# Feature-interaction kernel: row buffer cut from eight slots to four, and dense columns moved by direct DRAM-to-DRAM copies per group

A Trainium2 kernel in raw Bass, reviewed for correctness before it was run.

## The reference

~~~python
import numpy as np
import jax
import jax.numpy as jnp
def _softmax(x, axis=-1):
    return jax.nn.softmax(x, axis=axis)
def _gelu(x):
    return jax.nn.gelu(x, approximate=True)
def _silu(x):
    return jax.nn.silu(x)
def _sigmoid(x):
    return jax.nn.sigmoid(x)
def _layernorm(x, axis=-1, eps=1e-5):
    m = jnp.mean(x, axis=axis, keepdims=True)
    v = jnp.var(x, axis=axis, keepdims=True)
    return (x - m) / jnp.sqrt(v + eps)
def _scatter_add(tgt, idx, src, axis=0):
    return tgt.at[idx].add(src)
def _segment_sum(src, seg, n):
    return jax.ops.segment_sum(src, seg, n)
kernel_name = 'mk_rec_standalone_d1_rec_a5d531'
def setup_inputs(seed: int = 0):
    np.random.seed(seed)
    _w = jnp.asarray
    def _rec_inputs():
        import jax
        import jax.numpy as jnp
        _rk = jax.random.key(seed)
        r_sparse_features = -7.97023e-05 + 0.9999 * jax.random.normal(jax.random.fold_in(_rk, 1), (16384, 3328), jnp.float32)
        r_dense_features = -0.000514642 + 1.00011 * jax.random.normal(jax.random.fold_in(_rk, 2), (16384, 128), jnp.float32)
        return r_sparse_features, r_dense_features
    r_sparse_features, r_dense_features = _rec_inputs()
    def _L0_rec_setup():
        import jax, jax.numpy as jnp
        import numpy as np
        NUM_FEATURES = 26
        EMB_DIM = 128
        BATCH = 16384
        DENSE_DIM = 128
        _IU, _JU = np.triu_indices(NUM_FEATURES, k=1)
        key = jax.random.key(seed)
        k1, k2 = jax.random.split(key)
        sparse_features = jax.random.normal(k1, (BATCH, NUM_FEATURES * EMB_DIM), dtype=jnp.float32)
        dense_features = jax.random.normal(k2, (BATCH, DENSE_DIM), dtype=jnp.float32)
        return {'sparse_features': sparse_features, 'dense_features': dense_features}
    _L0_rec_all = _L0_rec_setup()
    _L0_rec_in = {k: v for k, v in _L0_rec_all.items() if k in ()}
    del _L0_rec_all
    return {
        "r_sparse_features": r_sparse_features,
        "r_dense_features": r_dense_features,
    }
def reference(r_sparse_features, r_dense_features):
    import jax
    import jax.numpy as jnp
    def _L0_rec_ref(sparse_features, dense_features):
        import jax, jax.numpy as jnp
        import numpy as np
        NUM_FEATURES = 26
        EMB_DIM = 128
        BATCH = 16384
        DENSE_DIM = 128
        _IU, _JU = np.triu_indices(NUM_FEATURES, k=1)
        B = sparse_features.shape[0]
        emb = sparse_features.reshape(B, NUM_FEATURES, EMB_DIM)
        gram = jnp.einsum('bfd,bgd->bfg', emb, emb)
        interactions = gram[:, _IU, _JU]
        return jnp.concatenate([sparse_features, interactions, dense_features], axis=1)
    y = _L0_rec_ref(r_sparse_features, r_dense_features)
    return y
_drawn_inputs = setup_inputs
def setup_inputs(seed=0):
    import zlib
    import numpy as np
    out = dict(_drawn_inputs(seed))
    spreads = {}
    factors = {}
    for name, (base, spread) in spreads.items():
        noise = np.random.default_rng([zlib.crc32(name.encode()), seed]).standard_normal(out[name].shape)
        drawn = base * np.exp(spread * noise) if base else spread * noise
        out[name] = jnp.asarray(drawn.astype(out[name].dtype))
    for name, factor in factors.items():
        out[name] = (out[name] * factor).astype(out[name].dtype)
    return out
~~~

## The kernel before

This version passed the check below.

~~~python
from contextlib import ExitStack
import concourse.bass as bass
from concourse import mybir
F32 = mybir.dt.float32
ALU = mybir.AluOpType
P = 128
QUAD = 32
NQUAD = P // QUAD
SLOTS = 8
AHEAD = 6
TCHUNK = 8
GCHUNK = 8
BANK = 512
def interactions_kernel(nc, sparse, dense, out):
    batch, sparse_w = sparse.shape
    dense_w = dense.shape[1]
    D = P
    NF = sparse_w // D
    NL = NF - 1
    pairs = NF * NL // 2
    row_w = sparse_w + pairs + dense_w
    tiles = batch // P
    groups = tiles // SLOTS
    assert out.shape[1] == row_w and tiles % SLOTS == 0 and NF <= QUAD
    first_pair = [f * NL - f * (f - 1) // 2 for f in range(NL)]
    tchunks = [(f, min(TCHUNK, NF - f)) for f in range(0, NF, TCHUNK)]
    gchunks = QUAD // GCHUNK
    PER_BANK = GCHUNK // 2
    TC, GC = len(tchunks), gchunks
    assert TC % 2 == 0 and GC % 2 == 0
    sparse_t = sparse.rearrange("(t p) n -> t p n", p=P)
    out_t = out.rearrange("(t p) n -> t p n", p=P)
    dense_t = dense.rearrange("(t p) n -> t p n", p=P)
    with ExitStack() as ctx:
        def sb(name, shape):
            return ctx.enter_context(nc.sbuf_tensor(name, shape, F32))
        def ps(name):
            return ctx.enter_context(nc.psum_tensor(name, [P, 2, BANK], F32))
        def sem(name):
            return ctx.enter_context(nc.semaphore(name))
        row_buf = sb("row_buf", [P, SLOTS, row_w])
        emb_t = [sb(f"emb_t{i}", [P, QUAD, NQUAD, QUAD]) for i in range(2)]
        gram = [sb(f"gram{i}", [P, NL, QUAD]) for i in range(2)]
        gram_rows = [sb(f"gram_rows{i}", [P, NL, QUAD]) for i in range(2)]
        ident = sb("ident", [P, P])
        turned_ps = [ps(f"turned_ps{i}") for i in range(2)]
        gram_ps = [ps(f"gram_ps{i}") for i in range(2)]
        loaded = [sem(f"loaded{k}") for k in range(SLOTS)]
        dense_loaded = [sem(f"dense_loaded{k}") for k in range(SLOTS)]
        stored = [sem(f"stored{k}") for k in range(SLOTS)]
        packed = [sem(f"packed{i}") for i in range(2)]
        pack_begun = sem("pack_begun")
        dense_copied = sem("dense_copied")
        zeroed = sem("zeroed")
        ident_ready = sem("ident_ready")
        turned = sem("turned")
        gathered = [sem(f"gathered{i}") for i in range(2)]
        gram_done = [sem(f"gram_done{i}") for i in range(2)]
        gram_moved = [sem(f"gram_moved{i}") for i in range(2)]
        gram_read = [sem(f"gram_read{i}") for i in range(2)]
        block = ctx.enter_context(nc.Block())
        START = 1
        def earlier(g, u):
            return g * (SLOTS // 2) + u // 2
        @block.sync
        def _(sp):
            def load(g, u, first=False):
                g, u = g + u // SLOTS, u % SLOTS
                if not first:
                    sp.wait_ge(stored[u], 16 * g)
                sp.dma_start(row_buf[:, u, 0:sparse_w], sparse_t[g * SLOTS + u]).then_inc(loaded[u], 16)
                sp.dma_start(row_buf[:, u, sparse_w + pairs:], dense_t[g * SLOTS + u]).then_inc(dense_loaded[u], 16)
            def group(g, first=False, last=False):
                for u in range(SLOTS):
                    sp.wait_ge(packed[u % 2], START + earlier(g, u) + 1)
                    sp.wait_ge(dense_loaded[u], 16 * (g + 1))
                    sp.dma_start(out_t[g * SLOTS + u][:, 0:row_w], row_buf[:, u, :]).then_inc(stored[u], 16)
                    if not (first and u + AHEAD < SLOTS or last and u + AHEAD >= SLOTS):
                        load(g, u + AHEAD)
            for u in range(SLOTS):
                load(0, u, first=True)
            group(0, first=True)
            with sp.Fori(1, groups - 1) as g:
                group(g)
            group(groups - 1, last=True)
            for u in range(SLOTS):
                sp.wait_ge(stored[u], 16 * groups)
        @block.tensor
        def _(pe):
            def turn(g, u, c):
                g, u = g + u // SLOTS, u % SLOTS
                f0, nf = tchunks[c]
                if c == 0:
                    pe.wait_ge(loaded[u], 16 * (g + 1))
                pe.wait_ge(gathered[c % 2], START + (g * SLOTS + u) * (TC // 2) + c // 2)
                for j in range(nf):
                    f = f0 + j
                    at = turned_ps[c % 2][:, j // 4, (j % 4) * P:(j % 4 + 1) * P]
                    last = nc.tensor.transpose(at, row_buf[:, u, f * D:(f + 1) * D], ident[:, :])
                last.then_inc(turned, 1)
            def products(g, u, c):
                emb = emb_t[u % 2]
                if c == 0:
                    for b in range(2):
                        pe.wait_ge(gathered[b], START + (g * SLOTS + (u + 1)) * (TC // 2))
                pe.wait_ge(gram_moved[c % 2], START + (g * SLOTS + u) * (GC // 2) + c // 2)
                for j in range(GCHUNK):
                    q = c * GCHUNK + j
                    n = NQUAD * NL
                    at = gram_ps[c % 2][:, j // PER_BANK, (j % PER_BANK) * n:(j % PER_BANK + 1) * n]
                    last = nc.tensor.matmul(at, emb[:, q, :, :].rearrange("d i f -> d (i f)"), emb[:, q, :, 0:NL], start=True, stop=True)
                last.then_inc(gram_done[u % 2], 1)
            def group(g, last):
                for u in range(SLOTS):
                    for c in range(max(TC, GC)):
                        if c < TC and not (last and u == SLOTS - 1):
                            turn(g, u + 1, c)
                        if c < GC:
                            products(g, u, c)
            for i in range(2):
                pe.sem_inc(gram_done[i], START)
            pe.wait_ge(ident_ready, 1)
            for c in range(TC):
                turn(0, 0, c)
            with pe.Fori(0, groups - 1) as g:
                group(g, False)
            group(groups - 1, True)
        @block.vector
        def _(dve):
            def gather(g, u, c):
                f0, nf = tchunks[c]
                dst = emb_t[u % 2][:, :, :, f0:f0 + nf].rearrange("d q i f -> d i q f")
                src = turned_ps[c % 2][:, :, :].rearrange("d a (b i q) -> d i q (a b)", b=4, i=NQUAD)[:, :, :, 0:nf]
                if c == 0:
                    dve.wait_ge(gram_done[u % 2], START + earlier(g, u) * GC)
                dve.wait_ge(turned, (g * SLOTS + u) * TC + (c + 1))
                nc.vector.tensor_copy(dst, src).then_inc(gathered[c % 2], 1)
            def turn_blocks(g, u):
                for b in range(2):
                    dve.wait_ge(gram_moved[b], START + (g * SLOTS + (u + 1)) * (GC // 2))
                dve.wait_ge(packed[u % 2], START + earlier(g, u))
                nc.vector.transpose(gram_rows[u % 2][:, :, :], gram[u % 2][:, :, :]).then_inc(gram_read[u % 2], 1)
            def group(g, last):
                for u in range(SLOTS):
                    if not (last and u == SLOTS - 1):
                        for c in range(TC):
                            gather(g + (u + 1) // SLOTS, (u + 1) % SLOTS, c)
                    turn_blocks(g, u)
            for i in range(2):
                dve.sem_inc(gathered[i], START)
                dve.sem_inc(gram_read[i], START)
                nc.vector.memset(emb_t[i][:, :, :, NF:], 0.0).then_inc(zeroed, 1)
            for c in range(TC):
                gather(0, 0, c)
            with dve.Fori(0, groups - 1) as g:
                group(g, False)
            group(groups - 1, True)
        @block.scalar
        def _(act):
            for i in range(2):
                act.sem_inc(gram_moved[i], START)
            with act.Fori(0, groups) as g:
                for u in range(SLOTS):
                    for c in range(GC):
                        act.wait_ge(gram_done[u % 2], START + earlier(g, u) * GC + (c + 1))
                        if c == 0:
                            act.wait_ge(gram_read[u % 2], START + earlier(g, u))
                        for i in range(NQUAD):
                            part = slice(i * QUAD, (i + 1) * QUAD)
                            src = gram_ps[c % 2][part, :, 0:PER_BANK * NQUAD * NL].rearrange(
                                "g b (q i f) -> g b q i f", q=PER_BANK, i=NQUAD)[:, :, :, i, :]
                            dst = gram[u % 2][part, :, c * GCHUNK:(c + 1) * GCHUNK].rearrange(
                                "g f (b q) -> g b q f", b=2)
                            last = nc.scalar.copy(dst, src)
                        last.then_inc(gram_moved[c % 2], 1)
        @block.gpsimd
        def _(pool):
            for i in range(2):
                pool.sem_inc(packed[i], START)
            nc.gpsimd.memset(ident[:], 0.0).then_inc(zeroed, 1)
            pool.wait_ge(zeroed, 3)
            nc.gpsimd.affine_select(out=ident[:], in_=ident[:], compare_op=ALU.not_equal, fill=1.0,
                                    base=0, pattern=[[-1, P]], channel_multiplier=1).then_inc(ident_ready, 1)
            with pool.Fori(0, groups) as g:
                for u in range(SLOTS):
                    pool.wait_ge(gram_read[u % 2], START + earlier(g, u) + 1)
                    pool.sem_inc(pack_begun, 1)
                    for f in range(NL):
                        at = sparse_w + first_pair[f]
                        last = nc.gpsimd.tensor_copy(row_buf[:, u, at:at + NL - f],
                                                     gram_rows[u % 2][:, f, f + 1:NF])
                    last.then_inc(packed[u % 2], 1)
_OUT = (16384, 3781)
def kernel(r_sparse_features, r_dense_features):
    import numpy as np
    import concourse.bacc as bacc
    from concourse.bass_utils import run_bass_kernel_spmd
    nc = bacc.Bacc("TRN2", target_bir_lowering=False, num_devices=1)
    arrays = {"sparse_dram": np.ascontiguousarray(r_sparse_features),
              "dense_dram": np.ascontiguousarray(r_dense_features)}
    args = [nc.dram_tensor(n, a.shape, F32, kind="ExternalInput").ap() for n, a in arrays.items()]
    out = nc.dram_tensor("out_dram", _OUT, F32, kind="ExternalOutput").ap()
    interactions_kernel(nc, *args, out)
    r = run_bass_kernel_spmd(nc, [arrays], core_ids=[0])
    return r.results[0]["out_dram"]
~~~

## The change

The row buffer stops carrying the dense features. Each slot holds only the sparse columns and the packed pair products, and the dense columns go straight from the input to the output in one DRAM-to-DRAM DMA per group of tiles. With four slots and a load-ahead of three, SBUF use falls and the per-slot dense loads and their semaphores disappear. A single `dense_copied` semaphore is waited on at the end so that the kernel does not finish before the dense columns have landed.

~~~diff
--- before.py
+++ after.py
@@ -5,10 +5,10 @@
 ALU = mybir.AluOpType
 P = 128
 QUAD = 32
 NQUAD = P // QUAD
-SLOTS = 8
-AHEAD = 6
+SLOTS = 4
+AHEAD = 3
 TCHUNK = 8
 GCHUNK = 8
 BANK = 512
 def interactions_kernel(nc, sparse, dense, out):
@@ -17,21 +17,22 @@
     D = P
     NF = sparse_w // D
     NL = NF - 1
     pairs = NF * NL // 2
-    row_w = sparse_w + pairs + dense_w
+    row_w = sparse_w + pairs
     tiles = batch // P
     groups = tiles // SLOTS
-    assert out.shape[1] == row_w and tiles % SLOTS == 0 and NF <= QUAD
+    assert out.shape[1] == row_w + dense_w and tiles % SLOTS == 0 and NF <= QUAD
     first_pair = [f * NL - f * (f - 1) // 2 for f in range(NL)]
     tchunks = [(f, min(TCHUNK, NF - f)) for f in range(0, NF, TCHUNK)]
     gchunks = QUAD // GCHUNK
     PER_BANK = GCHUNK // 2
     TC, GC = len(tchunks), gchunks
     assert TC % 2 == 0 and GC % 2 == 0
     sparse_t = sparse.rearrange("(t p) n -> t p n", p=P)
     out_t = out.rearrange("(t p) n -> t p n", p=P)
-    dense_t = dense.rearrange("(t p) n -> t p n", p=P)
+    dense_g = dense.rearrange("(g b) n -> g b n", g=groups)
+    out_g = out.rearrange("(g b) n -> g b n", g=groups)
     with ExitStack() as ctx:
         def sb(name, shape):
             return ctx.enter_context(nc.sbuf_tensor(name, shape, F32))
         def ps(name):
@@ -45,9 +46,8 @@
         ident = sb("ident", [P, P])
         turned_ps = [ps(f"turned_ps{i}") for i in range(2)]
         gram_ps = [ps(f"gram_ps{i}") for i in range(2)]
         loaded = [sem(f"loaded{k}") for k in range(SLOTS)]
-        dense_loaded = [sem(f"dense_loaded{k}") for k in range(SLOTS)]
         stored = [sem(f"stored{k}") for k in range(SLOTS)]
         packed = [sem(f"packed{i}") for i in range(2)]
         pack_begun = sem("pack_begun")
         dense_copied = sem("dense_copied")
@@ -68,24 +68,24 @@
                 g, u = g + u // SLOTS, u % SLOTS
                 if not first:
                     sp.wait_ge(stored[u], 16 * g)
                 sp.dma_start(row_buf[:, u, 0:sparse_w], sparse_t[g * SLOTS + u]).then_inc(loaded[u], 16)
-                sp.dma_start(row_buf[:, u, sparse_w + pairs:], dense_t[g * SLOTS + u]).then_inc(dense_loaded[u], 16)
             def group(g, first=False, last=False):
                 for u in range(SLOTS):
                     sp.wait_ge(packed[u % 2], START + earlier(g, u) + 1)
-                    sp.wait_ge(dense_loaded[u], 16 * (g + 1))
                     sp.dma_start(out_t[g * SLOTS + u][:, 0:row_w], row_buf[:, u, :]).then_inc(stored[u], 16)
                     if not (first and u + AHEAD < SLOTS or last and u + AHEAD >= SLOTS):
                         load(g, u + AHEAD)
+                sp.dma_start(out_g[g][:, row_w:], dense_g[g]).then_inc(dense_copied, 16)
             for u in range(SLOTS):
                 load(0, u, first=True)
             group(0, first=True)
             with sp.Fori(1, groups - 1) as g:
                 group(g)
             group(groups - 1, last=True)
             for u in range(SLOTS):
                 sp.wait_ge(stored[u], 16 * groups)
+            sp.wait_ge(dense_copied, 16 * groups)
         @block.tensor
         def _(pe):
             def turn(g, u, c):
                 g, u = g + u // SLOTS, u % SLOTS
~~~

## The check

The check is the build for the chip, then a run in the instruction-level simulator with its race detector on. The run must end, and the outputs must be finite and agree with the reference within bounds. The ways it can end:

A. it passes
B. a data race: two accesses to the same memory (SBUF, PSUM or DRAM) that nothing orders, a PSUM bank conflict among them
C. a semaphore race: a wait that different increments can meet, or an increment or clear that is not ordered with a wait and can change what the wait sees
D. deadlock or hang: instructions wait on each other for ever, whether the build finds the cycle, the simulator stops, or the run times out
E. NaN or inf turns up in an output or on the way
F. wrong values: finite, but they differ from the reference by more than the check allows
G. a read of memory that was never written or still holds another tile's data, or an access out of bounds
H. the build refuses the kernel: no space, an operand or instruction that the hardware rules do not allow, or a check of the builder such as low-precision accumulation
I. the chip stops the program with an error

## The review, before the run

Sizes after the change: 128 tiles, `groups` = 32, `row_w` = 3328 + 325 = 3653, and the output is 3781 wide. `row_buf` takes 4 × 3653 × 4 = 58,448 bytes per partition. Adding `emb_t` (32,768), `gram` and `gram_rows` (12,800) and `ident` (512) gives about 102 KiB, well inside SBUF. PSUM is unchanged at eight banks.

**Slot reuse, the main risk.** Number the tiles t = 4g + u. At step t, SP waits for `packed`, stores tile t, then issues the load of tile t+3 into the slot of tile t−1. That load waits on `stored[u] >= 16 * g` for its own g, which is exactly the count once tile t−1 is stored.
- First group: u=0 is skipped because tile 3 is already loaded. u=1..3 load tiles 4..6, each waiting for 16.
- Group 1, u=0 loads tile 7 after `stored[3] >= 16`.
- Last group: only u=0 loads (tile 127), after `stored[3] >= 16*31`.
- Every tile is loaded once.

**Pool against the store of the same slot.** Pool writes the pair columns of tile t+4 where the store of tile t was reading. The order runs from the `stored` wait to the load, then `loaded`, `turned`, `gathered`, `gram_done`, `gram_moved`, `gram_read` and Pool. The chain does not depend on the slot count. The same path orders the PE's reads of the sparse columns before their overwrite.

**Store without a `dense_loaded` wait.** The store now reads only sparse and pair columns. `packed` for the tile follows `loaded` for the tile through the same chain, so both are written by then. No read of the removed dense columns remains.

**Deadlock.** While producing tile t, PE also turns tile t+1. Before SP blocks on `packed` for tile t, it has issued loads through t+2 (through tile 3 at the start). Nothing waits on dense copies inside the loop.

**Counts that depend on SLOTS.** `earlier` becomes 2g + u//2 = t//2, correct because SLOTS is even. The waits using `g * SLOTS + u` still equal t. The parity buffers `emb_t[u % 2]`, `gram` and `gram_rows` still alternate across the group boundary. `turned` still ends at 512. Each `stored` semaphore ends at 32 × 16 = 512, matching the final wait.

**`dense_copied`.** Several copies may be in flight on one semaphore, where an intermediate value would not say which had landed. The only wait is `sp.wait_ge(dense_copied, 16 * groups)`. The copies number 1 + 30 + 1 = 32, so 512 is the full total and no subset can meet it.

**DRAM overlap, the least trusted place.** `out_g[g][:, row_w:]` is 512 rows of 128 elements at stride 3781, starting at column 3653. The row stores write columns 0..3652 of the same rows and are not all ordered with it. The bytes are disjoint: 3653 + 128 = 3781. Only a detector comparing bounding ranges of DRAM patterns would object. Groups cover disjoint blocks of 512 rows, and `dense` is only read.

**Shapes and operand rules.** `dense_g[g]` and `out_g[g][:, row_w:]` are both [512, 128] F32 with a contiguous last dimension. HWDGE makes no cast and no transpose here. At 512 rows over 16 engines, descriptors are about 33 per engine, far under the 65,535 limit on the Trainium skill's DMA page. Dynamic DRAM indexing by the loop variable was already used for `sparse_t` and `out_t`. The store is [128, 3653] on both sides.

**Numerics and initial values.** Transposes, matmuls, PSUM evacuation and packing are untouched. The zero padding in `emb_t` is still written before the first gather on the same engine. The dense columns are an exact copy.

Chances: A 0.90, B 0.04, C 0.015, D 0.01, E 0.002, F 0.01, G 0.003, H 0.015, I 0.005.

Forecast: A

## The result

The version passed the check.

## Which parts matter

Each of these was run through the same check:

- the change without its part at lines 80 to 88 (from `for u in range(SLOTS):`) of the kernel before: produced NaN or inf ("output 0 (16384, 3781): relative error nan (under 2e-2 is asked for); farthest at (0, 3653): nan for 1.2952638864517212; 2097152 of 61947904 elements are not finite")

## Why

**Dense columns.** They now have one writer, `sp.dma_start(out_g[g][:, row_w:], dense_g[g]).then_inc(dense_copied, 16)`. The run with part of the change left out fits this. Counting lines in the kernel before, the part at lines 80 to 88 covers this copy and the final `sp.wait_ge(dense_copied, 16 * groups)`. Without it, 2097152 elements were not finite, which is 16384 × 128, the whole dense region. The element reported farthest was (0, 3653), the first column after the 3328 + 325 that the row store writes. So no other instruction fills those columns, and the row stores stop at `row_w`.

That run dropped the copy and the wait together. It does not show what dropping the wait alone would do (not run).

**Two writers of the same rows.** The row stores and the dense copy of a group are not all ordered with each other. They share no byte, because their columns are disjoint: 0 to 3652 and 3653 to 3780. The passing run shows that the race detector accepts this. A store that still spanned all 3781 columns would write the dense columns too, from slot bytes that nothing loads any more, and not all of these stores are ordered with the dense copy (not run).

**One semaphore for 32 copies.** Nothing waits on a partial count. The copies are 1 + 30 + 1 = 32, and the wait asks for 16 × 32 = 512, so it can only be met by all of them. A wait inside the loop for one group's copy could be met partly by increments of a later copy, if one were in flight. The Trainium skill's page on DMA describes that case.

**Slot reuse.** With `SLOTS = 4` and `AHEAD = 3`, step t stores tile t and then loads tile t+3 into the slot of tile t−1. The load is held by `sp.wait_ge(stored[u], 16 * g)`. For example, tile 7 goes to slot 3 with g = 1 and waits for 16, which is the store of tile 3. Pool's later write of the pair columns in that slot follows from the load through `loaded`, `turned`, `gathered`, `gram_done`, `gram_moved` and `gram_read`.

**Look-ahead.** On PE, `turn(g, u + 1, c)` comes before `products(g, u, c)`, so tile t+1 must be loaded before tile t can be finished. On SP, the wait on `packed` for tile t comes before the load issued in that step. With a look-ahead of 3, loads through tile t+2 are already issued when SP blocks.

A look-ahead of 1 would stop at tile 3. SP would wait for `packed` of tile 3 before loading tile 4, while PE would wait for tile 4 before the products of tile 3. That follows from the code order and was not run.

**Counts.** `earlier` gives 2g + u//2, which equals t//2 because four is even, so the two-way buffers keep alternating across groups. An odd slot count above one would break this, but `tiles % SLOTS == 0` with 128 tiles refuses it.

**The dropped wait.** The store lost `sp.wait_ge(dense_loaded[u], 16 * (g + 1))`. It no longer reads anything that wait protected. The sparse columns are covered by `packed`, which comes after `loaded` in the same chain.

The evidence does not settle which single wait in the slot chain is needed, since no run removed one.

## On a chip

The pass says nothing about speed. The dense copy moves 512-byte runs, exactly the line-rate minimum on the Trainium skill's page on DMA, into rows 15,124 bytes apart, and that page says all DMAs share the same 16 engines. How these copies and the smaller slot count affect the row traffic was not measured.

## The review in hindsight

The forecast was right. The deciding steps were the arithmetic "3653 + 128 = 3781", which showed that the two unordered writers of one row share no byte (that the detector does not object to this was settled by the run), and the count "1 + 30 + 1 = 32" against the final wait. The partial run agrees with the first: the region left unfilled has exactly the size of the dense columns, and the element reported farthest lies in column 3653.

The slot trace by tile number was also sound, including the load skipped at the start and the single load in the last group.

One reason given is incomplete: "The zero padding in `emb_t` is still written before the first gather on the same engine". Program order on the Vector engine alone does not protect PE's read of the padding; with PE's wait on `gathered` before the products it does, and a second chain covers it too. The memsets increment `zeroed`, Pool runs `pool.wait_ge(zeroed, 3)` before the instruction that raises `ident_ready`, and PE runs `pe.wait_ge(ident_ready, 1)` before any transpose or product. The conclusion stands, because the change leaves that chain alone.

## What to carry to other kernels

When a region of an output moves from one DMA to another, check that the new writer covers exactly what the old one gave up, in columns and rows. Here the output without the new copy was non-finite in precisely that many elements. When several DMAs in flight share one completion semaphore, wait for the full total of those issued, since a smaller count does not tell which bytes have landed.
